# A change to a kernel

A Trainium2 kernel in Tile for eight cores. Each change is traced through the code before it is run; then its result is given, and at the end why.

## The reference

~~~python
import numpy as np
import jax
import jax.numpy as jnp
def _softmax(x, axis=-1):
    return jax.nn.softmax(x, axis=axis)
def _gelu(x):
    return jax.nn.gelu(x, approximate=True)
def _silu(x):
    return jax.nn.silu(x)
def _sigmoid(x):
    return jax.nn.sigmoid(x)
def _layernorm(x, axis=-1, eps=1e-05):
    m = jnp.mean(x, axis=axis, keepdims=True)
    v = jnp.var(x, axis=axis, keepdims=True)
    return (x - m) / jnp.sqrt(v + eps)
def _scatter_add(tgt, idx, src, axis=0):
    return tgt.at[idx].add(src)
def _segment_sum(src, seg, n):
    return jax.ops.segment_sum(src, seg, n)
kernel_name = 'mk_adj_resnorm_d2_adj_r2_8fed75'
def setup_float32(seed: int=0):
    np.random.seed(seed)
    _w = jnp.asarray
    def _rec_inputs():
        import jax
        import jax.numpy as jnp
        _gk = jax.random.key(0)
        x = -0.0005207 + 1.001 * jax.random.normal(jax.random.fold_in(_gk, 1), (8192, 128), jnp.float32)
        _a = jax.random.bernoulli(jax.random.fold_in(_gk, 2), 0.000976562, (8192, 8192))
        _a = jnp.logical_or(_a, jnp.eye(8192, dtype=bool))
        _af = _a.astype(jnp.float32)
        _af = _af * jax.random.uniform(jax.random.fold_in(_gk, 3), (8192, 8192), jnp.float32, 0.05, 1)
        adj = _af
        return (x, adj)
    x, adj = _rec_inputs()
    def _L0_gnn_setup():
        import jax, jax.numpy as jnp
        import numpy as np
        IN_DIM = 128
        OUT_DIM = 128
        N = 8192
        key = jax.random.key(0)
        k_x, k_adj, k_w, k_b = jax.random.split(key, 4)
        x = jax.random.normal(k_x, (N, IN_DIM), dtype=jnp.float32)
        adj = jax.random.uniform(k_adj, (N, N), dtype=jnp.float32)
        bound = 1.0 / np.sqrt(2 * IN_DIM)
        W = jax.random.uniform(k_w, (OUT_DIM, 2 * IN_DIM), dtype=jnp.float32, minval=-bound, maxval=bound)
        b = jax.random.uniform(k_b, (OUT_DIM,), dtype=jnp.float32, minval=-bound, maxval=bound)
        return {'x': x, 'adj': adj, 'W': W, 'b': b}
    _L0_gnn_all = _L0_gnn_setup()
    _L0_gnn_in = {k: v for k, v in _L0_gnn_all.items() if k in ('W', 'b')}
    del _L0_gnn_all
    def _L1_gnn_setup():
        import jax, jax.numpy as jnp
        import numpy as np
        ALPHA = 0.1
        N, F = (8192, 128)
        key = jax.random.key(0)
        k1, k2, k3 = jax.random.split(key, 3)
        x = jax.random.normal(k1, (N, F), dtype=jnp.float32)
        adj = jax.random.uniform(k2, (N, N), dtype=jnp.float32)
        h = jax.random.normal(k3, (N, F), dtype=jnp.float32)
        return {'x': x, 'adj': adj, 'h': h}
    _L1_gnn_all = _L1_gnn_setup()
    _L1_gnn_in = {k: v for k, v in _L1_gnn_all.items() if k in ('h',)}
    del _L1_gnn_all
    return {'x': x, 'adj': adj, 'L0_gnn_W': _L0_gnn_in['W'], 'L0_gnn_b': _L0_gnn_in['b'], 'L1_gnn_h': _L1_gnn_in['h']}
def reference_float32(x, adj, L0_gnn_W, L0_gnn_b, L1_gnn_h):
    import jax
    import jax.numpy as jnp
    def _L0_gnn_ref(x, adj, W, b):
        import jax, jax.numpy as jnp
        import numpy as np
        IN_DIM = 128
        OUT_DIM = 128
        N = 8192
        h_N = jnp.matmul(adj, x)
        h_cat = jnp.concatenate([x, h_N], axis=-1)
        out = jnp.maximum(jnp.einsum('nd,od->no', h_cat, W) + b, 0.0)
        return out
    def _L1_gnn_ref(x, adj, h):
        import jax, jax.numpy as jnp
        import numpy as np
        ALPHA = 0.1
        N, F = (8192, 128)
        return (1.0 - ALPHA) * (adj @ x) + ALPHA * h
    x = _layernorm(x + _L0_gnn_ref(x, adj, L0_gnn_W, L0_gnn_b), axis=-1)
    x = _layernorm(x + _L1_gnn_ref(x, adj, L1_gnn_h), axis=-1)
    return x
_drawn_inputs = setup_float32
def setup_float32(seed=0):
    import zlib
    import numpy as np
    out = dict(_drawn_inputs(seed))
    spreads = {}
    factors = {}
    for name, (base, spread) in spreads.items():
        noise = np.random.default_rng([zlib.crc32(name.encode()), seed]).standard_normal(out[name].shape)
        drawn = base * np.exp(spread * noise) if base else spread * noise
        out[name] = jnp.asarray(drawn.astype(out[name].dtype))
    for name, factor in factors.items():
        out[name] = (out[name] * factor).astype(out[name].dtype)
    return out
def setup_inputs():
    return {k: jnp.asarray(v).astype(jnp.bfloat16) for k, v in setup_float32(0).items()}
def reference(**inputs):
    out = reference_float32(**{k: v.astype(jnp.float32) for k, v in inputs.items()})
    return jax.tree.map(lambda v: v.astype(jnp.bfloat16), out)
~~~

## The kernel

This version passes the check below.

~~~python
from collections import deque
from concourse import bass, mybir
from concourse.libnrt import ArmIdentity
from concourse.masks import make_identity
from concourse.replica_groups import get_dma_mask_from_physical
FP = mybir.dt.float32
BF = mybir.dt.bfloat16
ALU = mybir.AluOpType
ACT = mybir.ActivationFunctionType
ENG = mybir.EngineType
GROUPS = [list(range(8))]
EPS = 1e-5
NQ = 8
FG = ((0, 1), (2, 3), (4, 5), (6,), (7,))
BANK = ((0, 0), (0, 1), (1, 0), (1, 1), (2, 0), (2, 1), (1, 2), (3, 0))
FGOF = {q: g for g, qs in enumerate(FG) for q in qs}
HN = 6
PREFETCH = 3
MM = 0.066
READY = (6.07, 9.25, 12.43, 15.8, 17.39, 19.59, 20.79, 22.16, 23.75, 26.29, 27.62, 29.21, 30.8, 33.34, 34.67, 36.26, 37.85, 40.39, 41.72, 43.31, 44.9, 47.44, 48.78, 50.36, 51.95, 54.49, 55.83, 57.42, 59.93, 62.99, 64.2, 65.4)
X1_IN = (23.17, 30.22, 37.27, 44.32, 51.37, 59.35, 64.81, 70.47)
def input_shard_spec():
    return {
        "x": (("core_b", "hbm"), None),
        "adj": (("core_a", "core_b"), None),
        "L1_gnn_h": (("core_a", "core_b"), None),
    }
def place(b, k):
    return 6 * b + k if k < 6 else 2 * k + b
def kernel(tc, ins, outs):
    nc = tc.nc
    x, adj, W, b, h = (ins[k] for k in ("x", "adj", "L0_gnn_W", "L0_gnn_b", "L1_gnn_h"))
    out = outs[0]
    pid = nc.sync.partition_id()
    blk = pid // 2
    half = pid % 2
    apid = nc.scalar.partition_id()
    with (
        tc.sbuf_pool(name="const", bufs=1) as cpool,
        tc.sbuf_pool(name="wk", bufs=2) as wk,
        tc.psum_pool(name="pacc", bufs=1) as pacc,
        tc.manual_schedule(engines={ENG.PE, ENG.DVE, ENG.Activation, ENG.SP, ENG.Pool}),
    ):
        idb = cpool.tile([128, 128], BF, name="idb")
        make_identity(nc, idb[:])
        ones = cpool.tile([128, 128], BF, name="ones")
        nc.gpsimd.memset(ones[:], 1.0)
        epst = cpool.tile([128, 1], FP, name="epst")
        nc.gpsimd.memset(epst[:], EPS)
        eps2 = cpool.tile([128, 1], FP, name="eps2")
        nc.gpsimd.memset(eps2[:], EPS / 0.81)
        seven = cpool.tile([128, 8], FP, name="seven")
        nc.gpsimd.memset(seven[:], 1.0)
        warm = cpool.tile([128, 1], FP, name="warm")
        nc.scalar.activation(warm[:], seven[:, bass.ds(apid, 1)], ACT.Abs_reciprocal_sqrt, bias=epst[:])
        wsb = cpool.tile([128, 256], BF, name="wsb")
        bsb = cpool.tile([128, 128], BF, name="bsb")
        nc.gpsimd.memset(bsb[:], 0.0)
        xown = cpool.tile([128, 8, 128], BF, name="xown")
        wT = cpool.tile([128, 2, 128], BF, name="wT")
        xT = cpool.tile([128, 8, 128], BF, name="xT", tag="xT")
        adjT = [cpool.tile([128, 32, 128], FP, name=f"adjT{q}") for q in range(NQ)]
        x1all = [cpool.tile([128, 8, 128], BF, name=f"x1all{q}") for q in range(NQ)]
        x1t = cpool.tile([128, 8, 128], FP, name="x1t")
        adjv = adj[:, :].rearrange("(p s) (a g m) -> s a g p m", p=128, a=4, g=4)
        hv = h[:, :].rearrange("(p s) d -> p s d", s=16)
        def ln_stats(y, n):
            st = wk.tile([128, n, 6], FP, name=f"st{n}")
            mv = wk.tile([128, n, 2], FP, name=f"mv{n}")
            for k in range(n):
                nc.vector.bn_stats(st[:, k, :], y[:, k, :])
            for k in range(n):
                nc.vector.bn_aggr(mv[:, k, :], st[:, k, :])
            return mv
        def ln_norm_pool(y, mv, dst, n):
            rs = wk.tile([128, n, 1], FP, name=f"rs{n}")
            nc.scalar.activation(rs[:], mv[:, :, 1:2], ACT.Abs_reciprocal_sqrt, bias=epst[:])
            for k in range(n):
                nc.gpsimd.tensor_scalar(dst[:, k, :], y[:, k, :], mv[:, k, 0:1], rs[:, k, :], ALU.subtract, ALU.mult)
        def ln_norm(y, mv, dst, n, eps=None):
            rs = wk.tile([128, n, 1], FP, name=f"rs{n}")
            nc.scalar.activation(rs[:], mv[:, :, 1:2], ACT.Abs_reciprocal_sqrt, bias=(eps or epst)[:])
            for k in range(n):
                nc.vector.tensor_scalar(dst[:, k, :], y[:, k, :], mv[:, k, 0:1], rs[:, k, :], ALU.subtract, ALU.mult)
        acc = [pacc.tile([128, 4, 128], FP, name=f"acc{i}") for i in range(4)]
        def blockT(q, a, kk):
            return adjT[q][:, a * 8 + kk // 2, :].bitcast(BF).rearrange("p (i e) -> p e i", e=2)[:, kk % 2, :]
        wps = [pacc.tile([128, 4, 128], FP, name=f"wp{i}") for i in range(2)]
        todo = sorted(((rc, kc, a) for rc in range(NQ) for kc in range(NQ) for a in range(4)),
                      key=lambda u: (FGOF[u[0]], u[1], u[0], u[2]))
        started, laid, avail = set(), set(), {}
        clk = {"pe": 0.0}
        def l1_mm(rc, kc, a):
            bank, i = BANK[rc]
            for r in (2 * a, 2 * a + 1):
                nc.tensor.matmul(acc[bank][:, i, :], lhsT=blockT(rc, a, place(r % 2, kc)),
                                 rhs=x1all[kc][:, r, :], start=bank not in started and rc != 7,
                                 stop=(kc == NQ - 1 and r == 7), skip_group_check=True)
                started.add(bank)
            clk["pe"] += 2 * MM
        def l1_until(t, most=1000):
            while clk["pe"] < t and most:
                most -= 1
                u = next((u for u in todo if (u[0], u[2]) in laid and clk["pe"] >= avail.get(u[1], 1e9)), None)
                if u is None:
                    nxt = min((v for v in avail.values() if v > clk["pe"]), default=t)
                    clk["pe"] = min(t, nxt)
                else:
                    todo.remove(u)
                    l1_mm(*u)
        st8 = {}
        def send(cc, i, dst, mine):
            inc = cc.remote_dma_broadcast_einops(dst, mine, remote_sem=cc.sems[i], repeat="R p f -> S p R f")
            cc.wait_inc(cc.sems[i], inc, acquire=[dst])
        def epi_a(q):
            y = wk.tile([128, 1, 128], FP, name="y1")
            nc.vector.scalar_tensor_tensor(y[:, 0, :], wps[q // 4][:, q % 4, :], 0.0, xown[:, q, :], ALU.max, ALU.add)
            st8["ln"] = (y, ln_stats(y, 1))
        def epi_b(q):
            x1 = wk.tile([128, 1, 128], BF, name="x1")
            ln_norm(*st8["ln"], x1, 1)
            send(st8["cc"], q, x1all[q][:], x1[:, 0, :])
            if q < HN:
                nc.gpsimd.tensor_copy(x1t[:, q, :], x1[:, 0, :])
            else:
                nc.gpsimd.tensor_add(x1t[:, q, :], x1t[:, q, :], x1[:, 0, :])
        ov = out[:, :].rearrange("(a p s) d -> p a (s d)", a=4, s=16)
        def leave(g, o):
            n, k0 = len(FG[g]), FG[g][0]
            og = st8["ogs"][g]
            send(st8["cc"], g, og[:].rearrange("p r k d -> p r (k d)"), o[:].rearrange("p k d -> p (k d)"))
            if n == 1:
                s = place(0, k0)
                nc.sync.dma_start(out=ov[:, :, s * 128:(s + 2) * 128], in_=og[:].rearrange("p (a b) k d -> p a (b k d)", b=2))
                return
            for bb in range(2):
                s = place(bb, k0)
                nc.sync.dma_start(out=ov[:, :, s * 128:(s + n) * 128],
                                  in_=og[:].rearrange("p (a b) k d -> b p a (k d)", b=2)[bb])
        with (
            tc.sbuf_pool(name="xp", bufs=1) as xpool,
            tc.sbuf_pool(name="nat", bufs=4) as npool,
        ):
          xall = xpool.tile([128, 4, 16, 128], BF, name="xall")
          xmine = xpool.tile([128, 2048], BF, name="xmine")
          with tc.collective(replica_groups=GROUPS, shared_outs=[t[:] for t in (*x1all, xall)], sems=NQ + 1) as cc:
            st8["cc"] = cc
            nats = deque()
            home = {c.logical: c.pa for k in range(128) for c in (ArmIdentity(k, n=128),)}
            def spread_x():
                nc.scalar.copy(xall[:].rearrange("p a k d -> p (a k d)")[:, bass.ds(apid % 4 * 2048, 2048)], xmine[:])
                for arm in tc.SwitchCoreId([ENG.Pool], n=128):
                    a = arm.logical % 4
                    me = home[arm.logical]
                    got = 0
                    for i in range(1, 4):
                        to = home[arm.logical - a + (a + i) % 4]
                        mask = get_dma_mask_from_physical(me.phys, to.phys)
                        cc.remote_dma(xall[:, a].rearrange("p k d -> p (k d)"), xmine[:], remote_sem=cc.sems[NQ],
                                      pid=to.pnc, routing_id=to.rid, dma_engine_mask=mask)
                        got += get_dma_mask_from_physical(to.phys, me.phys).bit_count()
                    cc.wait_inc(cc.sems[NQ], got, acquire=[xall[:]])
            def load(n, held=False):
                if n >= 4 * NQ:
                    return
                q, a = n // 4, n % 4
                nt = npool.tile([128, 4, 512], BF, name="nat")
                if held:
                    nc.gpsimd.memset(nt[0:1, 0, 0:2], 0.0)
                nc.sync.dma_start(
                    out=nt[:],
                    in_=adjv[bass.ds(place(half, q), 1), a].rearrange("b g (c v) m -> (b g) c v m", v=4))
                nats.append(nt)
                if n == 0:
                    nc.sync.dma_start(out=wsb[:], in_=W[:, :])
                    nc.sync.dma_start(out=bsb[0:1, :], in_=b[:].unsqueeze(0))
                if n == 27:
                    hsb = st8["hsb"] = cpool.tile([128, 8, 128], BF, name="hsb", tag="xT")
                    nc.sync.dma_start(out=hsb[:, 0:6, :], in_=hv[:, bass.ds(place(half, 0), 6), :])
                    nc.sync.dma_start(out=hsb[:, 6:8, :],
                                      in_=hv.rearrange("p (k b) d -> b p k d", b=2)[bass.ds(half, 1), :, 6:8, :]
                                      .rearrange("b p k d -> (b p) k d"))
            nc.sync.dma_start(out=xmine[:], in_=x[:, :].rearrange("(p k) d -> p (k d)", k=16))
            load(0)
            spread_x()
            for n in range(1, PREFETCH):
                load(n, held=n == 1)
            ts = READY
            nc.tensor.matmul(acc[3][:, 0, :], lhsT=idb[:], rhs=idb[:], start=True, stop=True)
            later, soon = {}, {}
            for n in range(4 * NQ):
                q, a = n // 4, n % 4
                if a == 0:
                    hps = pacc.tile([128, 128], FP, name="hps", tag="hps", bufs=2)
                load(n + PREFETCH)
                nt = nats.popleft()
                for i in range(0, 8, 4):
                    if i:
                        for act in soon.pop(n, ()):
                            act()
                    nc.vector.transpose(
                        adjT[q][:, a * 8 + i:a * 8 + i + 4, :].rearrange("p s (t v) -> p v s t", v=4),
                        nt[:].bitcast(FP).rearrange("p v (t s) -> p v s t", s=8)[:, :, i:i + 4])
                l1_until(ts[n])
                if n == 3:
                    for gg in range(2):
                        px = acc[gg][:].rearrange("p k d -> p (k d)").bitcast(BF).rearrange("p (k d) -> p k d", k=8)
                        for k in range(4):
                            nc.tensor.transpose(px[:, k, :], xown[:, gg * 4 + k, :], idb[:])
                        nc.scalar.copy(xT[:, gg * 4:(gg + 1) * 4, :], px[:, 0:4, :])
                for kk in range(16):
                    nc.tensor.matmul(hps[:], lhsT=xall[:, a, kk, :], rhs=blockT(q, a, kk),
                                     start=(a == 0 and kk == 0), stop=(a == 3 and kk == 15))
                clk["pe"] = max(clk["pe"], ts[n]) + 16 * MM
                laid.add((q, a))
                if n == 2:
                    xf = xall[:].rearrange("p a s d -> p (a s) d")
                    row0 = apid // 2 * 16
                    nc.scalar.copy(xown[:, 0:6, :], xf[:, bass.ds(row0 + place(apid % 2, 0), 6), :])
                    for k in (6, 7):
                        nc.scalar.copy(xown[:, k, :], xf[:, bass.ds(row0 + place(apid % 2, k), 1), :].rearrange("p s d -> p (s d)"))
                    pw = acc[2][:].rearrange("p k d -> p (k d)").bitcast(BF).rearrange("p (k d) -> p k d", k=8)
                    for k in range(2):
                        nc.tensor.transpose(pw[:, k, :], wsb[:, k * 128:(k + 1) * 128], idb[:])
                    nc.scalar.copy(wT[:], pw[:, 0:2, :])
                if n == 28:
                    hsb = st8["hsb"]
                    nc.vector.scalar_tensor_tensor(x1t[:, 0:HN, :], hsb[:, 0:HN, :], 0.1, x1t[:, 0:HN, :],
                                                   ALU.mult, ALU.add)
                    nc.scalar.mul(x1t[:, HN:, :], hsb[:, HN:, :], 0.1)
                for act in later.pop(n, ()):
                    act()
                ks = {3: (0,), 4: (1, 2, 3), 5: (4, 5, 6, 7)}.get(n, ())
                for k in ks:
                    nc.tensor.matmul(wps[k // 4][:, k % 4, :], lhsT=ones[:], rhs=bsb[:], start=k % 4 == 0, stop=False,
                                     skip_group_check=True)
                for k in ks:
                    nc.tensor.matmul(wps[k // 4][:, k % 4, :], lhsT=xT[:, k, :], rhs=wT[:, 0, :], start=False,
                                     stop=False, skip_group_check=True)
                clk["pe"] += 2 * len(ks) * MM
                if a == 3:
                    hT = wk.tile([128, 128], BF, name="hT")
                    nc.scalar.copy(hT[:], hps[:])
                    l1_until(clk["pe"] + 0.55)
                    nc.tensor.matmul(wps[q // 4][:, q % 4, :], lhsT=hT[:], rhs=wT[:, 1, :],
                                     start=False, stop=True, skip_group_check=True)
                    clk["pe"] += 0.1
                    avail[q] = X1_IN[q]
                    later[n + 1] = [lambda q=q: epi_a(q)]
                    soon[n + 2] = [lambda q=q: epi_b(q)]
            for acts in (later, soon):
                for act in sum(acts.values(), []):
                    act()
            l1_until(avail[NQ - 1])
        with tc.sbuf_pool(name="og", bufs=1) as opool:
            ogs = [opool.tile([128, 8, len(qs), 128], BF, name=f"og{g}") for g, qs in enumerate(FG)]
            with tc.collective(replica_groups=GROUPS, shared_outs=[t[:] for t in ogs], sems=len(FG)) as cc:
                st8["cc"], st8["ogs"] = cc, ogs
                nc.scalar.mul(acc[3][:, 0, :], x1t[:, 7, :], 1 / 0.9)
                for g, qs in enumerate(FG):
                    n, k0 = len(qs), qs[0]
                    for u in [u for u in todo if u[0] in qs]:
                        l1_mm(*u)
                    if g == len(FG) - 1:
                        y = acc[3][:, 0:1, :]
                        mv = ln_stats(y, 1)
                        o = wk.tile([128, 1, 128], BF, name="o1")
                        ln_norm(y, mv, o, 1, eps2)
                        leave(g, o)
                        continue
                    y = wk.tile([128, n, 128], FP, name=f"y{n}")
                    nc.vector.scalar_tensor_tensor(y[:], acc[BANK[k0][0]][:, BANK[k0][1]:BANK[k0][1] + n, :], 0.9, x1t[:, k0:k0 + n, :],
                                                   ALU.mult, ALU.add)
                    mv = ln_stats(y, n)
                    o = wk.tile([128, n, 128], BF, name=f"o{n}")
                    ln_norm(y, mv, o, n)
                    leave(g, o)
~~~

## The check

Each version is built for the chip and then run in the instruction-level simulator with its race detector on. The run must end, and the outputs must be finite and agree with the reference within bounds. A version can fail by a data race, a semaphore race, a deadlock, NaN or inf, wrong values, a read of memory that it has not written, or a refusal by the build. The simulator fills memory that was never written with NaN and refuses most reads of bytes that still belong to an earlier tile. Tile gives a tile its slot at its first write; tiles of one tag take their slots in the order in which the code first writes them, while other ready work may be reordered; a deadlock over slots is found when the kernel is built. The race detector takes semaphore waits and drains, with what follows from them, as order. Queue order serves between TensorE's matmuls and transposes, except in the row-tile case below; on another engine it does not order a compute instruction's write after an earlier compute instruction's read, whatever the distance. It also counts as data races, when nothing orders them, two engines on one PSUM bank and 32-partition quadrant, reads included; two matmuls from different row tiles of one tiling mode into one bank and quadrant; and two Pool instructions in which different Q7 cores both read or both write the same 16 partitions, the cores being counted from each operand's start partition. A wait on an engine's compute instruction covers its earlier compute instructions. Most reads of SBUF or PSUM bytes last written under another tensor's name are refused, padding included.

## Change 1, to the kernel above

~~~diff
--- before.py
+++ after.py
@@ -17,8 +17,8 @@
 HN = 6
 PREFETCH = 3
 MM = 0.066
-READY = (6.07, 9.25, 12.43, 15.8, 17.39, 19.59, 20.79, 22.16, 23.75, 26.29, 27.62, 29.21, 30.8, 33.34, 34.67, 36.26, 37.85, 40.39, 41.72, 43.31, 44.9, 47.44, 48.78, 50.36, 51.95, 54.49, 55.83, 57.42, 59.93, 62.99, 64.2, 65.4)
-X1_IN = (23.17, 30.22, 37.27, 44.32, 51.37, 59.35, 64.81, 70.47)
+READY = (6.07, 11.53, 13.04, 14.63, 16.22, 19.13, 20.34, 21.54, 22.75, 32.98, 34.18, 35.38, 36.59, 42.9, 44.11, 45.31, 46.52, 52.52, 53.72, 54.93, 56.13, 63.93, 65.14, 66.34, 67.55, 74.19, 75.4, 76.6, 77.8, 84.34, 85.54, 86.74)
+X1_IN = (6.17, 7.38, 8.59, 21.99, 34.4, 44.33, 53.94, 65.36)
 def input_shard_spec():
     return {
         "x": (("core_b", "hbm"), None),
~~~

### Trace

1. The diff has one hunk with two lines. `READY` supplies `ts[n]` for `l1_until(ts[n])`. `X1_IN` supplies `avail[q]`. Both steer which `l1_mm` units are emitted where in the TensorE program, so they touch the order of matmuls on `acc[0..3]` and reads of `x1all[kc]` and `adjT[rc]`. No shape, tag or semaphore count changes.

2. Is `x1all[q]` read before `epi_b(q)` sends it? `avail[q]` is set at the end of n=4q+3, while `epi_b(q)` runs in the middle of trip 4q+5. The exposed call is `l1_until(ts[4q+4])`.
   - n=0: 6.07+1.056=7.126. n=1: 12.586. n=2: 14.096. n=3: 14.63+1.056+0.132=15.818, to 16.368, then 16.468.
   - n=4: ts is 16.22, below 16.468, so nothing is emitted. The clock becomes 17.524, then 17.92 after the `ks` work.
   - n=5: `epi_b(0)` comes first, then `l1_until(19.13)` emits 5 units.

3. The same gap for later q:
   - n=8: clock 23.476 against 22.75.
   - n=12: 37.194 against 36.59.
   - n=16: 47.224 against 46.52.
   - n=20: 56.844 against 56.13.
   - n=24: 68.254 against 67.55.
   - n=28: 78.518 against 77.8.

   None emits, so no early read of `x1all` occurs and the suspicion closes. Each send with its `wait_inc` precedes the reads in the code.

4. Do the L1 groups meet the scratch uses of the banks? `pw` uses `acc[2]` at n=2 and `px` uses `acc[0]` and `acc[1]` at n=3. The first L1 matmul is at n=5, so its `start` comes after these. Bank 1 first starts with rc 2 at n=9 and bank 2 with rc 4 at n=17. rc 6 joins bank 1 later without a start and on other columns, which the Trainium skill's PSUM page allows, since cleared bits make its first write overwrite.

5. Bank 3 is different. rc 7 is emitted with `start=bank not in started and rc != 7`, hence always False, and relies on `nc.scalar.mul(acc[3][:, 0, :], x1t[:, 7, :], 1 / 0.9)` in the last collective. Can any rc 7 unit be emitted before that line? `todo` sorts rc 7 last, but `(7, 0)` is laid at n=28, so one is taken once all available units with rc≤6 are gone. Before kc 7 arrives these number 7·7·4=196.

6. Units emitted per trip, at 0.132 each:
   - n=5: 5; n=7: 3; n=9: 10; n=10: 2; n=11: 4. Total 24.
   - n=13: 15; n=14: 2; n=15: 6. Total 47.
   - n=17: 21; n=18: 2; n=19: 6. Total 76.
   - n=21: 29; n=22: 2; n=23: 6. Total 113.
   - n=25: from 69.31, 37 units reach 74.194; n=26: 2; n=27: 6. Total 158.

   With kc≤5 the non-rc-7 supply is 168, so 10 remain.

7. At n=28 the clock reaches 79.574. At n=29 kc 6 opens 28 more, making 38 non-rc-7 units. `l1_until(84.34)` takes 37 (84.458), total 195; the clock becomes 85.514. At n=30, 85.514 < 85.54 takes the 196th, and the clock becomes 86.702.

8. At n=31, 86.702 < 86.74 finds no rc≤6 unit and takes (7, 0, 0). The clock becomes 87.89 after `hps`. Then `l1_until(clk["pe"] + 0.55)` takes five more: (7,0,1), (7,0,2), (7,0,3), (7,1,0), (7,1,1). That is six rc 7 units, twelve matmuls, into `acc[3][:, 0, :]`. An error of one unit in the count would leave about five.

9. They are removed from `todo`. `nc.scalar.mul` then replaces the region. The PSUM page says ScalarE writes do not touch `has_written`, and the early `idb` matmul set those bits, so later rc 7 matmuls add onto the seed alone. The twelve contributions are lost. Is this unordered? Both accesses are to one tile, so the write is ordered after the matmuls, and the result is finite.

10. Size of the loss: 12 of 64 source blocks of 128 rows drop out for the 128 rows of rc 7 on every core. With about eight random neighbours of weight near 0.5 per row, around 1.5 are missing per row, and the layernorm passes this on.

11. The final `l1_until(avail[NQ - 1])` has 65.36, below the clock, and adds nothing. No cycle arises, since every L1 read follows its send. The forecast is wrong values in the rc 7 rows, certain on every schedule.

Verdict before the run: it gives wrong values (chance of passing: 4 in 100).

### Result

The version gave wrong values.

~~~text
AssertionError: relative error 1.084059e-01 > 2e-2
assert 0.10840590436063398 < 0.02
~~~

## Trying a fix

Steps 8 and 9 found this fault: the early rc 7 matmuls, overwritten by `nc.scalar.mul` on `acc[3]`, produce the relative error 1.084059e-01 against 2e-2. While the seed overwrites its region, the repair must keep every rc 7 unit behind it; filtering `l1_until` does so at any timing and keeps both tables.

~~~diff
--- before.py
+++ after.py
@@ -102,5 +102,5 @@
             while clk["pe"] < t and most:
                 most -= 1
-                u = next((u for u in todo if (u[0], u[2]) in laid and clk["pe"] >= avail.get(u[1], 1e9)), None)
+                u = next((u for u in todo if u[0] != 7 and (u[0], u[2]) in laid and clk["pe"] >= avail.get(u[1], 1e9)), None)
                 if u is None:
                     nxt = min((v for v in avail.values() if v > clk["pe"]), default=t)
~~~

At n=31 the filter finds nothing and the clock moves to 86.74, so the loop ends. All 32 rc 7 units stay in `todo` until the last group, behind the seed, and add onto it through the bits set by the `idb` matmul. Other groups keep their order and starts. No tile, semaphore or space total changes. The remaining risk is a second fault that the wrong values hid; steps 2 to 4 argue against one. Chance of passing: 94 in 100.

The patched version passed the check.

The run confirms that holding rc 7 out of `l1_until` cures the fault, with both new tables kept; the patched version was not run on a chip. It gives up the early place of the six rc 7 units that the change issued ahead of the last collective. Keeping them there would need another form, such as the one the other groups use: give rc 7 a start, drop the seed, and let the evacuation multiply by 0.9, add `x1t` and normalise with `epst` (not run).

## Why change 1 failed

The deciding rule is in the code: the seed overwrites its region, so every matmul meant to be part of that sum has to come after it. The PSUM page of the Trainium skill adds that ScalarE writes leave `has_written` as it was. In the passing kernel only the timing constants protected the seed: its clock ended while units with rc≤6 were still available. A chip would lose the same terms (not run).

The trace in hindsight. The forecast was right, by the real cause. Steps 7 to 9 decided it, and they hold. The recount gives the same totals of 24, 47, 76, 113 and 158, then 37 units at n=29, one at n=30, one rc 7 unit at n=31 and five after it.

The clocks of steps 2 and 3 also recount, so a read of `x1all` before its send has no part in this failure. The patched version leaves that hazard to the constants, and it does not arise with these.

The result settles that the loss exceeds the bound, which step 10 had only estimated. The hedge of one unit in step 8 is not needed. No step rested on left-out lines.

To carry over. When timing constants steer which matmuls a build-time clock emits, replay that clock to the last trip and check that no unit accumulating onto an engine-written seed is emitted before the line that writes the seed.
